# A change to a kernel

A Trainium2 kernel in raw Bass. Each change is traced through the code before it is run; then its result is given, and at the end why.

## The inputs

From the reference program:

~~~python
kernel_name = 'mk_gnn_resnorm_d4_gnn_r16_839b92'
~~~

The reference program's inputs, by name, type and shape:

~~~text
x: float32 [6250, 256]
src: int32 [106250]
dst: int32 [106250]
edge_weight: float32 [106250]
L0_gnn_w_self: float32 [256, 256]
L0_gnn_w_neigh: float32 [256, 256]
L1_gnn_W1: float32 [3, 256, 256]
L1_gnn_b1: float32 [3, 256]
L1_gnn_W2: float32 [3, 256, 256]
L1_gnn_b2: float32 [3, 256]
L1_gnn_eps: float32 [3]
L1_gnn_gamma: float32 [3, 256]
L1_gnn_beta: float32 [3, 256]
L2_gnn_W_gc: float32 [256, 256]
L2_gnn_b_gc: float32 [256]
L2_gnn_W_res: float32 [256, 256]
L2_gnn_b_res: float32 [256]
L2_gnn_Wg: float32 [256, 64]
L2_gnn_bg: float32 [64]
L2_gnn_w1: float32 [64, 256, 512]
L2_gnn_b1: float32 [64, 512]
L2_gnn_w2: float32 [64, 512, 256]
L2_gnn_b2: float32 [64, 256]
L2_gnn_gamma: float32 [256]
L2_gnn_beta: float32 [256]
L3_gnn_weight: float32 [256, 256]
L3_gnn_learnable_diag: float32 [256]
L3_gnn_bias: float32 [256]
~~~

## The kernel

This version passes the check below. Parts that the changes do not touch are left out, as marked.

~~~python
import itertools
import concourse.bass as bass
from concourse import mybir
from contextlib import ExitStack
N = 6250
E = 106250
D = 256
P = 128
NT = -(-N // P)
LAST = N - (NT - 1) * P
NPAD = NT * P
QT = 4
# ... lines 13 to 16 left out
HALF = 6
ROUND = 2 * HALF
ER = -(-EC // (2 * ROUND)) * 2
NCH = (-(-((E + (P - 1) * NT) // P) // HALF) | 1) * HALF
NH = NCH // HALF
NR = (NH + 1) // 2
EW = NCH
REC_ROWS = NCH * P + P * EW
PASSES = 6
# ... lines 26 to 37 left out
def general(nc, ctx, a, out, PS):
# ... lines 39 to 48 left out
    def dram(name, shape, dt=f32):
        return nc.dram_tensor(f"general_{name}", shape, dt, kind="Internal").ap()
# ... lines 51 to 64 left out
    B1C = sb("B1C", 2)
# ... lines 66 to 92 left out
    def bank(b, w=512, off=0):
        return PS[:, b * 512 + off:b * 512 + off + w]
# ... lines 95 to 139 left out
    s_m1 = sem("hidden_ready")
# ... lines 141 to 215 left out
        def link(self, ins):
            ins.then_inc(self.s, 1)
            self.at = self.at + 1
            self.n += 1
            wait(self.e, self.s, self.at) if self.alone else self.e.wait_ge(self.s, self.at)
            self.alone = False
        def count(self, ins):
            ins.then_inc(self.s, 1)
            self.at = self.at + 1
            self.n += 1
# ... lines 226 to 235 left out
        last = NT - (NQ - 1) * QT
# ... lines 237 to 266 left out
    def wmat(m, k):
        return WA[:, (m * 2 + k) * D:(m * 2 + k + 1) * D]
# ... lines 269 to 302 left out
        mm = nc.tensor.matmul
# ... lines 304 to 362 left out
        fn = nc.scalar.activation
# ... lines 364 to 382 left out
        for q, nt, _ in groups(act):
# ... lines 384 to 389 left out
        for q, nt, _ in groups(act):
# ... lines 391 to 472 left out
        for q, nt, _ in groups(dve):
# ... lines 474 to 482 left out
        for q, nt, _ in groups(dve, V, 6):
# ... lines 484 to 694 left out
        mm = nc.tensor.matmul
# ... lines 696 to 819 left out
        fn = nc.scalar.activation
# ... lines 821 to 854 left out
        def normalise(key, q, nt, dst, second=0):
# ... lines 856 to 931 left out
    def general_dve(dve):
        V = Steps(dve, s_dve)
# ... lines 934 to 1041 left out
        def add_half(k, i, h, more=True):
# ... lines 1043 to 1046 left out
            for j, t in enumerate(at_tile):
# ... lines 1048 to 1051 left out
                slot = h * HALF + j
# ... lines 1053 to 1067 left out
        def statistics(key, q, nt, second=0):
# ... lines 1069 to 1167 left out
WT = 18
# ... lines 1169 to 1173 left out
GC = 3
GT = WT // GC
SLOTS = 9
MORE = 3
RING = (SLOTS + MORE) // GC
RS = D + 4
CW = 3 * WT
STORED = 24
DENSE = [t for t in range(NT - 2) if t * STORED // (NT - 2) != (t + 1) * STORED // (NT - 2)]
# ... lines 1183 to 1203 stand in the diff
QB = [NT * n // QN for n in range(QN + 1)]
HEAD = QB[QA]
# ... lines 1206 to 1210 left out
XB = sorted({b for a, e in zip(QB, QB[1:]) for b in (a, (a + e + 1) // 2)} | {NT})
XN = len(XB) - 1
XA = 3
XW = max(b - a for a, b in zip(XB, XB[1:])) * P
RP = 2 * D
HST = RP + 2
PL = NT * HST
HNB = 3
# ... lines 1219 to 1221 left out
BIN = 64
BC = 26
STOREB = 21
# ... lines 1225 to 1252 stand in the diff
            taken = {e for e, *_ in ends}
            last = next(e for e in itertools.count(last) if e % GT in (1, 3) and e not in taken)
        else:
            last += (2 - last) % GT
        ends.append((last, q, "dense" if k in DENSE_PASSES else "weighted", i))
    assert len({e for e, *_ in ends}) == NT
    return sorted(ends)
SEQ = [_sequence(k) for k in range(PASSES)]
PLACE = [{tile: p for p, (_, tile, _, _) in enumerate(seq)} for seq in SEQ]
EVENTS = [{} for _ in range(PASSES)]
for _k in range(PASSES):
    for _p, (_e, _t, _, _) in enumerate(SEQ[_k]):
# ... lines 1265 to 1275 left out
REBUILD = [{} for _ in range(PASSES + 1)]
for _k in range(1, 5):
# ... lines 1278 to 1284 stand in the diff
LN_BN = 5 * NT
# ... lines 1286 to 1292 left out
assert max(COUNT_AT) < GROUPS[2]
# ... lines 1294 to 1302 stand in the diff
    f32r, u8 = mybir.dt.float32r, mybir.dt.uint8
# ... lines 1304 to 1306 left out
    with ctx:
# ... lines 1308 to 1320 left out
        def dram(name, shape, dt=f32):
            return nc.dram_tensor(name, shape, dt, kind="Internal").ap()
        frows = dram("edge_rows", (3, FLEN), i32)
        b5_dram = dram("bins_by_source", (P, 2 * NT * BC))
        tables = {0: a["x"], 5: dram("table5", (NPAD, D))}
# ... lines 1326 to 1332 stand in the diff
        ACC, Hb, X = (HH[:, n * NT * D:(n + 1) * NT * D] for n in range(3))
# ... lines 1334 to 1339 left out
        BB = -(-(WIDE_AT + XA * XW) // 8) * 8
# ... lines 1341 to 1350 left out
        TZT = sb("TZT", 2 * D)
        TM1 = sb("TM1", D)
# ... lines 1353 to 1355 left out
        B1C = sb("B1C", 2)
# ... lines 1357 to 1407 left out
        s_un = sem("bins_unpacked")
# ... lines 1409 to 1414 left out
        s_bd = sem("block_counts_moves_and_one_hots_built")
        s_bp = sem("block_ranks_begun_and_lanes_moved")
        s_oxs = sem("source_lane_one_hots_built")
        s_oxd = sem("target_lane_one_hots_built")
        s_bb = sem("block_banks_done")
        s_be = sem("block_banks_copied")
# ... lines 1421 to 1427 left out
        s_as = [sem(f"dense_tile{j}_stored") for j in range(2)]
        s_al = [sem(f"dense_part{j}_loaded") for j in range(QA)]
        s_ax = sem("dense_parts_widened")
        s_dq = sem("dense_parts_done")
# ... lines 1432 to 1444 left out
        s_m1 = sem("hidden_ready")
# ... lines 1446 to 1494 left out
        def bank(b, w=512, off=0):
            return PS[:, b * 512 + off:b * 512 + off + w]
# ... lines 1497 to 1516 left out
        HB = BB + 2 * NT * BC + 8 * WT + 3 * WT + 5 * WT // 2 + 2 * NT * (WT + 1) + 2 * NT + WT * BC * 5 // 2 + 8 * BC
# ... lines 1518 to 1520 left out
        spot, limit = [0], [PL]
        def scratch(cols, dt=f32):
            v = HH[:, spot[0]:spot[0] + cols]
            spot[0] += cols
            assert spot[0] <= limit[0]
            return v.bitcast(dt) if dt != f32 else v
        iota1 = scratch(2 * P)
        iota1b = scratch(P, bf16)
        UP = scratch(2)
        WXS = [scratch(2 * P) for _ in range(OWN)]
        WXD = [scratch(4 * P) for _ in range(OWN)]
        AW32 = [scratch(4 * P) for _ in range(OWN)]
        RAW5 = [scratch(2 * BC) for _ in range(2)]
        BINS5 = [scratch(4 * BC).rearrange("p (f c) -> p f c", f=4) for _ in range(2)]
        UNI = [scratch(BC, i32) for _ in range(3)]
        assert spot[0] <= NT * D
        OXS = [scratch(P, bf16) for _ in range(OXN)]
        OXD = [scratch(2 * P, bf16) for _ in range(OXN)]
        AST = [scratch(BC * P // 2, u8) for _ in range(2)]
# ... lines 1540 to 1545 stand in the diff
        BS = [scratch(WT), scratch(WT), bank(7, WT, 256)] + [scratch(WT) for _ in range(6)]
        BSI = [scratch(WT, i32) for _ in range(3)]
# ... lines 1548 to 1564 left out
        BINS = [scratch(4 * BC).rearrange("p (f c) -> p f c", f=4) for _ in range(2)]
# ... lines 1566 to 1591 left out
        spot[0], limit[0] = BB, AB_AT - 5 * D
# ... lines 1593 to 1617 left out
        spot[0] = 0
# ... lines 1619 to 1640 left out
            def link(self, ins):
                ins.then_inc(self.s, 1)
                self.at = self.at + 1
                self.n += 1
                wait(self.e, self.s, self.at) if self.alone else self.e.wait_ge(self.s, self.at)
                self.alone = False
# ... lines 1647 to 1678 left out
        def wmat(m, k):
            return WA[:, (m * 2 + k) * D:(m * 2 + k + 1) * D]
# ... lines 1681 to 1685 left out
        def slot_count(k, n, slot):
            return 16 * (n // RING + 1) + (16 * len(range(slot, 2 * NT, 8)) if k == 5 and slot < 8 else 0)
        def combine_count(n):
            return 16 * (len(range(n % 8 // GC, GBASE[5], RING)) + n // 8 + 1)
# ... lines 1690 to 1696 stand in the diff
        def operands_before(k, t):
# ... lines 1698 to 1706 left out
        def wait_planes(e, m, at=range(HNB)):
            for j in at:
                late = sum(by_pool(n) for n in range(j, m, HNB))
                early = len(range(j, m, HNB)) - late
                if early:
                    e.wait_ge(s_pl[j], 16 * early)
# ... lines 1713 to 1716 left out
        def hid(k, q):
            return (k - 1) * NT + q
# ... lines 1719 to 1727 left out
            return OHS[s][:, t * NE:(t + w) * NE]
# ... lines 1729 to 1735 stand in the diff
                more_made = min(made + PAIRS, known)
                if step == g:
                    return range(made, more_made)
                made = more_made
            return range(made, 2 * NT) if g >= STEPS[4] else range(0)
# ... lines 1741 to 1747 stand in the diff
                return bank(sums_bank(v), w), s_wq, NB * (v + 1)
            return bank((sparse_before(k) + i) % 2, w), s_prod, group(k, i * GT + GT - 1) + 1
        def tile_at(k, p):
# ... lines 1751 to 1758 stand in the diff
            return [(u, g - BUILD_AT[u]) for u, (of, _) in enumerate(BUILT) if of == k and 0 <= g - BUILD_AT[u] <= LASTB[k]]
        def weighted(u):
            return SUMMED.index(BUILT[u]) if BUILT[u] in SUMMED else None
        def pair_at(u, pos):
            own = BUILT[u][1] // 4
            return ([m for m in range(NB - 1) if m != own] + [NB - 1, own])[pos]
# ... lines 1765 to 1771 stand in the diff
            return 4 + (2 * ((NB * u + pos) % 2) if BUILT[u][0] == 5 else 0)
        def sums_bank(v):
# ... lines 1774 to 1779 stand in the diff
            return [b for b in range(4 * m, 4 * m + 4) if b < NT]
# ... lines 1781 to 1787 stand in the diff
        def rows_needed(k, r):
# ... lines 1789 to 1805 left out
        def _(sp):
# ... lines 1807 to 1818 left out
            def weights(k):
# ... lines 1820 to 1822 left out
                def vector(slot, src):
                    sp.dma_start(row(slot), src.partition_broadcast(P)).then_inc(s_w, 16)
# ... lines 1825 to 1859 left out
                    sp.dma_start(X0[0:LAST, (NT - 1) * D:NT * D], a["x"][(NT - 1) * P:N, :]).then_inc(s_x, 16)
# ... lines 1861 to 1866 stand in the diff
                m = new_row(k, p)
# ... lines 1868 to 1895 left out
            def widened_of(q):
# ... lines 1897 to 1906 stand in the diff
                if r == 0 and k == 1:
                    for j in range(2):
                        sp.wait_ge(s_as[j], 16 * len(range(j, ND, 2)))
# ... lines 1910 to 1916 stand in the diff
                        sp.wait_ge(s_u, nth(0, max(PLACE[0][q] for q in over)) + 1)
# ... lines 1918 to 1922 left out
            for k in range(5):
                if k in (1, 2, 3):
                    wait_planes(sp, k * NT)
# ... lines 1926 to 1938 stand in the diff
                        for q in range(QA):
                            load_quarter(k + 1, q)
                    for of, q in REFILL.get((k, g), []):
                        load_quarter(of, q)
                    if k == 0:
# ... lines 1944 to 1949 stand in the diff
# ... lines 1950 to 2000 left out
            sp.wait_ge(s_cmp, len(SPARSE[5]))
# ... lines 2002 to 2014 left out
# ... lines 2015 to 2021 stand in the diff
# ... lines 2022 to 2035 left out
        def _(pool):
# ... lines 2037 to 2052 left out
            def gather(k, g):
# ... lines 2054 to 2059 left out
                for j in range(GC):
                    c = g % GT * GC + j
                    at_rows = IDX5[:, t * WT + c:t * WT + c + 1] if k == 5 else R[:, t, 1, c:c + 1].bitcast(u32)
                    slot = n % RING * GC + j
                    dense = k in DENSE_PASSES
                    to = slot_row(k, slot, 0, RP).bitcast(f32) if dense else slot_row(k, slot, 0, D)
                    pool.indirect_dma_start(to, None, planes[k] if dense else tables[k],
                                            bass.IndirectOffsetOnAxis(ap=at_rows, axis=0)).then_inc(s_slot[slot], 16)
# ... lines 2068 to 2106 left out
        def _(pe):
# ... lines 2108 to 2121 left out
            def products(k, g):
# ... lines 2123 to 2127 left out
                for i in range(GC):
                    slot = n % RING * GC + i
                    c = g % GT * GC + i
                    pe.wait_ge(s_slot[slot], slot_count(k, n, slot))
# ... lines 2132 to 2138 left out
                    else:
                        last = mm(bank(j % 2, D), slot_pick(k, slot), slot_row(k, slot, 0, D), start=c == 0, stop=c == WT - 1)
                last.then_inc(s_prod, 1)
# ... lines 2142 to 2148 stand in the diff
                        pe.wait_ge(s_z, operands_before(*HELD[n - 2]))
                    if t == XB[x]:
                        pe.wait_ge(s_ax, e + 1)
                    if i == 0 and t % 3 == 0:
                        r = rebuilt(k, t // 3)
                        if r == 0:
                            pe.wait_ge(s_clean, 2)
                        if r == FIRST_ROWS // 3:
                            pe.wait_ge(s_clean, 3)
                        pe.wait_ge(s_rl[r % 3], 16 * (r // 3 + 1))
                    at_block = e % XA * XW + (t - XB[x]) * P
                    if k > 1:
                        last = mm(bank(5 + n % 2, RP), WIDE[:, at_block:at_block + P], plane(0, t, RP), start=t == 0, stop=t == NT - 1)
                    for m in range(2 if k == 1 else 0):
                        w = D + 2 if k == 1 and m == 1 else D
                        last = mm(bank(5 + n % 2, w), WIDE[:, at_block:at_block + P], plane(m, t, w), start=t == 0 and m == 0,
                                  stop=t == NT - 1 and m == 1, skip_group_check=True)
                    if t == XB[x + 1] - 1:
                        last.then_inc(s_dq, 1)
            def block_ranks(b, n):
                if n == 2:
                    pe.wait_ge(s_bd, 3 * b + 1)
                    mm(bank(7, NT), tri[:, :], BCNT, start=True, stop=True).then_inc(s_bp, 1)
                if n == 9:
                    pe.wait_ge(s_bd, 3 * b + 2)
# ... lines 2174 to 2177 left out
            def blocks_of(u, pos, b, sources, targets, slot):
                m, t = pair_at(u, pos), BUILT[u][1]
                spare = (slot - 1) % len(sources)
                for j in range(1 if m == NB - 1 else 2):
                    w = P if m == NB - 1 else 2 * P
                    own = 2 * m + j == t // 2
                    last = mm(bank(b, w, j * 2 * P), sources[slot][:, j * P:(j + 1) * P], targets[slot][:, j * 2 * P:j * 2 * P + w],
                              start=True, stop=not own, skip_group_check=True)
                    for c, half in ((0, 1), (1, 0), (1, 1)) if own else ():
                        o = (2 * c + half) * P
                        last = mm(bank(b, P, j * 2 * P + t % 2 * P), sources[spare][:, c * P:(c + 1) * P], targets[spare][:, o:o + P],
                                  start=False, stop=c == half == 1, skip_group_check=True)
                return last
            def count_blocks(u, pos):
                f = NB * u + pos
# ... lines 2193 to 2200 stand in the diff
                    pe.wait_ge(s_wp, f + 1)
# ... lines 2202 to 2208 stand in the diff
            def weighted_products(u, pos):
                v = weighted(u)
# ... lines 2211 to 2219 left out
                for s in sources:
                    last = mm(bank(sums_bank(v), D), AW32[f % OWN][:, s % 4 * P:(s % 4 + 1) * P], x_tile(SUMMED[v][0], s),
# ... lines 2222 to 2230 stand in the diff
                    for pos in weighted_places(u, n - 3):
# ... lines 2232 to 2238 left out
            def transposes(k, p):
# ... lines 2240 to 2243 left out
                if n:
                    pe.wait_ge(s_zt, n)
                if k in (0, 5) and n or k == 1 and p == 0:
                    pe.wait_ge(s_u, n)
                held = [TZ[:, :]]
                if k == 0:
                    held.append(tile(X0, tile_at(k, p)))
                if k == 4:
# ... lines 2252 to 2257 left out
            def hidden(k, q):
# ... lines 2259 to 2267 stand in the diff
                n = nth(k, q)
                if k in (1, 2, 3):
                    pe.wait_ge(s_m1, hid(k, q) + 1)
# ... lines 2271 to 2303 left out
                last.then_inc(s_lg, 1)
# ... lines 2305 to 2311 stand in the diff
                        products(k, g)
# ... lines 2313 to 2393 left out
            for g, j, c in chunks(pe):
# ... lines 2395 to 2401 left out
                before = slots[j]
# ... lines 2403 to 2407 left out
            for t in range(NT):
                pe.wait_ge(s_csq, t + 1)
                lanes = onesl[:, :] if t == NT - 1 else ones[:, :]
# ... lines 2411 to 2434 left out
        def _(act):
# ... lines 2436 to 2451 left out
            def operand(p):
# ... lines 2453 to 2457 left out
                fn(TZ[:, :], sums, ACT.Copy).then_inc(s_z, 1)
            def copy_transposes(k, q):
                n = nth(k, q)
                act.wait_ge(s_t, n + 1)
                if k in (1, 2, 3) and q:
                    act.wait_ge(s_mm1, hid(k, q))
# ... lines 2464 to 2466 left out
                fn(TZT[:, 0:w], bank(2, w), ACT.Copy).then_inc(s_zt, 1)
            def hidden(k, q):
                act.wait_ge(s_mm1, hid(k, q) + 1)
# ... lines 2470 to 2476 stand in the diff
                m = new_row(k, p)
# ... lines 2478 to 2489 left out
            def gate_copy(p):
                act.wait_ge(s_gate, p + 1)
                if p:
# ... lines 2493 to 2503 stand in the diff
                for pos in weighted_places(u, n - 2) if weighted(u) is not None else ():
                    f = NB * weighted(u) + pos
                    w = len(bins_of(pair_at(u, pos))) * P
                    act.wait_ge(s_bw, f + 1)
                    if f >= OWN:
                        act.wait_ge(s_wq, f - OWN + 1)
                    fn(AW32[f % OWN][:, 0:w], bank(weighted_bank(u, pos), w), ACT.Copy).then_inc(s_bwe, 1)
            def keep_bins(b):
                act.wait_ge(s_bd, 3 * b + 3)
                t = BINNED[b][1]
                new = BINS[b % 2][:, 2:4, :]
                for half in range(2):
                    lanes = slice(half * BIN, (half + 1) * BIN)
# ... lines 2517 to 2519 left out
                    if odd:
                        fn(B5[lanes, :, t, BC - 2:BC - 1], new[lanes, :, BC - 2:BC - 1], ACT.Copy)
                fn(B5[:, :, t, BC - 1:BC], new[:, :, BC - 1:BC], ACT.Copy).then_inc(s_bin, 1)
# ... lines 2523 to 2540 stand in the diff
                fn(to, to, ACT.Relu, bias=ones[:, 0:1], scale=-1.0).then_inc(s_oxs, 1)
            def weighted_one_hots(u, pos):
                fw = NB * weighted(u) + pos
                f = NB * u + pos
                act.wait_ge(s_oxs, f + 1)
                act.wait_ge(s_oxd, f + 1)
                if fw >= OWN:
                    act.wait_ge(s_bw, fw - OWN + 2)
# ... lines 2549 to 2559 left out
                    source_one_hots(u, pos)
# ... lines 2561 to 2568 stand in the diff
                    act.wait_ge(s_dq, e - XA + 1)
                lo, w = (XB[x] - QB[q]) * P, (XB[x + 1] - XB[x]) * P
                fn(WIDE[:, e % XA * XW:e % XA * XW + w], AB[n % QA][:, lo:lo + w], ACT.Copy).then_inc(s_ax, 1)
            def one_pass(k):
                for g in range(STEPS[k]):
# ... lines 2574 to 2577 left out
                    if g == 1:
                        act.wait_ge(s_w, w_count(k))
                    if k == 3 and g == 3:
                        act.wait_ge(s_deg, 2)
                    for of, e in WIDEN.get((k, g), []):
                        widen(of, e)
                    for u, n in build_step(k, g):
                        block_copies(u, n)
                    for name, p in events(k, g):
                        if name == "Z" and k == 0:
                            operand(p)
                        if name == "T":
# ... lines 2590 to 2610 left out
            fn(B1T, bank(2, 4 * NE), ACT.Copy).then_inc(s_b1c, 1)
            act.wait_ge(s_b1c, 1)
            def expert_copy_in(j, c):
# ... lines 2614 to 2616 left out
                fn(XTB[j], bank(0, D), ACT.Copy).then_inc(s_xt, 1)
# ... lines 2618 to 2620 left out
            def first_weights(c):
                wait(act, s_here_w, needs[c])
                fn(W1S[c % 2], HH[:, DS(slots[c] + W_AT, 2 * HID)], ACT.Copy).then_inc(s_w1, 1)
# ... lines 2624 to 2676 left out
        def _(dve):
# ... lines 2678 to 2700 left out
            def picks(k, g):
# ... lines 2702 to 2708 left out
                for j in range(GC):
                    c = t * WT + g % GT * GC + j
                    slot = n % RING * GC + j
# ... lines 2712 to 2719 left out
            def sort_into_bins(b, n):
                of, t = BINNED[b]
# ... lines 2722 to 2725 left out
                if n == 0:
# ... lines 2727 to 2751 left out
                    v.tensor_reduce(BCNT, ohs, AX.X, ALU.add).then_inc(s_bd, 1)
# ... lines 2753 to 2776 left out
                if n == 7:
# ... lines 2778 to 2780 left out
                    v.tensor_tensor(MVF, OHC.unsqueeze(2).broadcast_to((P, WT, 5, BC)),
                                    FLDP.rearrange("p f k -> p k f").unsqueeze(3).broadcast_to((P, WT, 5, BC)), ALU.mult).then_inc(s_bd, 1)
                if n == 10:
                    dve.wait_ge(s_bp, 2 * b + 2)
# ... lines 2785 to 2791 stand in the diff
                    moved = lambda f: bank(7, BC, 64 + f * BC)
# ... lines 2793 to 2800 stand in the diff
            def block_build(u, n):
# ... lines 2802 to 2808 stand in the diff
                    raw, bins = RAW5[i % 2], BINS5[i % 2]
# ... lines 2810 to 2816 left out
                    v.tensor_copy(bins[:, 3, :], raw[:, BC:2 * BC]).then_inc(s_un, 1)
                    dve.wait_ge(s_un, i + 1)
# ... lines 2819 to 2840 stand in the diff
                t = SPARSE[5][i]
# ... lines 2842 to 2877 left out
                if n == 5:
                    dve.wait_ge(s_cpp, i + 1)
                    moved = lambda f: bank(7, WT, 64 + f * WT)
# ... lines 2881 to 2886 left out
                    v.scalar_tensor_tensor(IDX5[:, c], PREST[:, 0:WT], float(P), moved(0), ALU.mult, ALU.add).then_inc(s_cmp, 1)
# ... lines 2888 to 2893 left out
            def one_hot(g):
# ... lines 2895 to 2900 left out
                v.tensor_tensor(OHH, LANES1[:, 0:NT].unsqueeze(1).broadcast_to((P, HCH, NT)),
                                SHIP.unsqueeze(2).broadcast_to((P, HCH, NT)), ALU.is_equal).then_inc(s_oh, 1)
            def background(k, g):
                for b, n in bin_step(k, g):
                    sort_into_bins(b, n)
                for u, n in build_step(k, g):
# ... lines 2907 to 2914 stand in the diff
                        V.link(v.tensor_scalar(OHI, SRCI, 7, None, ALU.arith_shift_right))
# ... lines 2916 to 2920 left out
                if k == 3:
# ... lines 2922 to 2925 left out
                    if g == 1:
                        dve.wait_ge(s_degq, 1)
# ... lines 2928 to 2935 stand in the diff
                        v.tensor_copy(onesb[:, :], ones[:, :])
# ... lines 2937 to 3079 left out
            def one_pass(k):
# ... lines 3081 to 3087 left out
                for g in range(STEPS[k]):
                    ahead = g + 2
# ... lines 3090 to 3117 left out
                    if k == 0 and g == GROUPS[0] - 10:
                        for j in range(2):
                            dve.wait_ge(s_as[j], 16 * len(range(j, ND, 2)))
                        dve.wait_ge(s_wq, NB * len(WEIGHTED[0]))
                        assert all(SEQ[0][PLACE[0][q]][0] + OFFSETS[0]["F"] < g for q in range(NT) if X0_AT + q * D < FIRST_ROWS * HST)
                        v.memset(PLANES3[:, 0:FIRST_ROWS, RP:HST].bitcast(f32), 1.0).then_inc(s_clean, 1)
            def block_constants():
# ... lines 3125 to 3127 left out
                V.link(v.memset(UP, 0.0))
                v.memset(UP[BIN:P, 0:1], float(P))
# ... lines 3130 to 3135 stand in the diff
                one_pass(k)
# ... lines 3137 to 3304 left out
~~~

## The check

Each version is built for the chip and then run in the instruction-level simulator with its race detector on. The run must end, and the outputs must be finite and agree with the reference within bounds. A version can fail by a data race, a semaphore race, a deadlock, NaN or inf, wrong values, a read of memory that it has not written, or a refusal by the build. The simulator fills memory that was never written with NaN and refuses most reads of bytes that still belong to an earlier tile. The race detector takes semaphore waits and drains, with what follows from them, as order. Queue order serves between TensorE's matmuls and transposes, except in the row-tile case below; on another engine it does not order a compute instruction's write after an earlier compute instruction's read, whatever the distance. It also counts as data races, when nothing orders them, two engines on one PSUM bank and 32-partition quadrant, reads included; two matmuls from different row tiles of one tiling mode into one bank and quadrant; and two Pool instructions in which different Q7 cores both read or both write the same 16 partitions, the cores being counted from each operand's start partition. A wait on an engine's compute instruction covers its earlier compute instructions. Most reads of SBUF or PSUM bytes last written under another tensor's name are refused, padding included.

## Change 1, to the kernel above

~~~diff
--- before.py
+++ after.py
@@ -1183,21 +1183,37 @@
 ND = len(DENSE)
 DENSE_PASSES = (1, 2, 3, 4)
 WEIGHTED = {0: DENSE[1:16:2], 5: sorted(DENSE[1::2] + DENSE[6:7])}
-SPARSE = [[t for t in range(NT) if t not in (DENSE if k in DENSE_PASSES else WEIGHTED[k])] for k in range(PASSES)]
+EARLY_SPARSE = [t for t in range(NT) if t not in DENSE]
+LATE = EARLY_SPARSE[2::3][:7]
+LATE4 = LATE[1::2] + LATE[:1]
+HELD_IN = {1: DENSE, 2: sorted(DENSE + LATE), 3: sorted(DENSE + LATE), 4: sorted(DENSE + LATE4)}
+STORED_AT = {t: i for i, t in enumerate(DENSE + LATE)}
+NS = len(STORED_AT)
+DBASE = [sum(len(HELD_IN[j]) for j in DENSE_PASSES if j < k) for k in range(PASSES)]
+SPARSE = [[t for t in range(NT) if t not in (HELD_IN[k] if k in DENSE_PASSES else WEIGHTED[k])] for k in range(PASSES)]
 GROUPS = [GT * len(SPARSE[k]) for k in range(PASSES)]
 GBASE = [sum(GROUPS[:k]) for k in range(PASSES + 1)]
-DSTEPS = GT * (len(SPARSE[1]) - 2)
+DSTEPS = {k: GT * (len(SPARSE[k]) - 2) for k in DENSE_PASSES}
 APART = 9
-SORTED1 = 13
+SORTED1 = 15
+APART1 = 2 * APART
+PACE1 = 16
+APART3 = 10
 SHORT = {0: 0, 1: 2, 2: 4, 3: 5, 4: 6, 5: 7, 6: 9, 8: 10, 9: 11}
-BINNED = [(0, t) for t in DENSE] + [(1 if j < SORTED1 else 3, t) for j, t in enumerate(SPARSE[1])]
-BIN_AT = [APART * i for i in range(ND)] + [3 + 11 * (i % SORTED1) for i in range(NT - ND)]
-BUILT = [(0, t) for t in DENSE] + [(5, t) for t in WEIGHTED[5]]
+UNHELD = [t for t in EARLY_SPARSE if t not in LATE]
+SORT_LATER = [t for pair in zip(LATE, UNHELD) for t in pair] + UNHELD[len(LATE):]
+assert sorted(SORT_LATER) == EARLY_SPARSE
+BINNED = [(0, t) for t in DENSE] + [(1 if j < SORTED1 else 3, t) for j, t in enumerate(SORT_LATER)]
+BIN_AT = [APART * i for i in range(ND)] + [3 + (APART * i if i < SORTED1 else APART3 * (i - SORTED1)) for i in range(NT - ND)]
+BUILT = [(0, t) for t in DENSE] + [(1, t) for t in LATE] + [(5, t) for t in WEIGHTED[5]]
+BIN_OF = [BINNED.index(b) if b in BINNED else None for b in BUILT]
 PACE = GT * (NT - len(WEIGHTED[5])) // len(WEIGHTED[5]) - 1
-BUILD_AT = [APART * i for i in range(ND)] + [PACE * i for i in range(len(WEIGHTED[5]))]
+BUILD_AT = [BIN_AT[b] for b in BIN_OF[:NS]] + [PACE * i for i in range(len(WEIGHTED[5]))]
 SUMMED = [(k, t) for k in (0, 5) for t in WEIGHTED[k]]
 NB = 13
 OXN = 12
+OXN1 = 4
+ASN1 = 2
 OWN = 3
 QN = 7
 QA = 4
@@ -1225,28 +1241,28 @@
 MCR = 120
 WBUF = 8
 PACK_AT = [1 + 25 * i // 8 for i in range(len(SPARSE[5]))]
-LASTB = {0: 26, 5: 7 + PACE}
+LASTB = {0: 26, 1: 14 + PACE1, 5: 7 + PACE}
 OFFSETS = [dict(Z=1, T=2, L=3, A=4, F=5, Q=6, F2=7, N=8, R=9, S=10)] + \
     [dict(O=-1, Z=1, T=2, H=3, L=4, F=5, Q=6, F2=7, R=8, S=9)] * 2 + \
     [dict(O=-1, Z=1, T=2, H=3, L=4, X=4, F=5, Q=6, F2=7, Q2=8, F3=9, N=9, R=10, S=11)] + \
     [dict(O=-1, Z=1, T=2, L=4, F=5, GT=6, G=8, LG=9), dict(Z=1, T=2, L=3, F=4, Q=5, F2=6, N=7)]
 STEPS = [GROUPS[k] + max(9, *OFFSETS[k].values()) for k in range(PASSES)]
-def dense_step(b):
-    return (b - HEAD) * DSTEPS // (ND * NT - HEAD) if b >= HEAD else -1
+def dense_step(k, b):
+    return (b - HEAD) * DSTEPS[k] // (len(HELD_IN[k]) * NT - HEAD) if b >= HEAD else -1
 def widened_at(k, e):
     i, x = divmod(e, XN)
     b = i * NT + XB[x]
     if b < HEAD:
         return k - 1, GROUPS[k - 1] + HEAD_AT[b] - 1
-    return k, max(0, dense_step(b) - 1)
+    return k, max(0, dense_step(k, b) - 1)
 def freed_at(k, q):
     i, n = divmod(q, QN)
     return widened_at(k, i * XN + max(x for x in range(XN) if XB[x] < QB[n + 1]))
 def _sequence(k):
     ends = [(GT * j + GT - 1, q, "sparse", j) for j, q in enumerate(SPARSE[k])]
-    for i, q in enumerate(DENSE if k in DENSE_PASSES else WEIGHTED[k]):
+    for i, q in enumerate(HELD_IN[k] if k in DENSE_PASSES else WEIGHTED[k]):
         if k in DENSE_PASSES:
-            last = dense_step((i + 1) * NT - 1)
+            last = dense_step(k, (i + 1) * NT - 1)
         else:
             last = BUILD_AT[BUILT.index((k, q))] + LASTB[k]
         if k in DENSE_PASSES:
@@ -1278,7 +1294,7 @@
     _at = 0
     for _r in range(RBG):
         _stored = max(SEQ[_k - 1][PLACE[_k - 1][t]][0] for t in range(3 * _r, min(3 * _r + 3, NT))) + OFFSETS[_k - 1]["S"]
-        _at = max(_at + 1, _stored + 2, (GROUPS[0] - 6 if _k == 1 else DSTEPS + 1) + _r)
+        _at = max(_at + 1, _stored + 2, (GROUPS[0] - 6 if _k == 1 else DSTEPS[_k - 1] + 1) + _r)
         REBUILD[_k][_at] = _r
 FIN_BN = 4 * NT
 FIN_5 = FIN_BN + NQ
@@ -1294,9 +1310,9 @@
 WIDEN = {}
 REFILL = {}
 for _k in DENSE_PASSES:
-    for _e in range(ND * XN):
+    for _e in range(len(HELD_IN[_k]) * XN):
         WIDEN.setdefault(widened_at(_k, _e), []).append((_k, _e))
-    for _q in range(QA, ND * QN):
+    for _q in range(QA, len(HELD_IN[_k]) * QN):
         REFILL.setdefault(freed_at(_k, _q - QA), []).append((_k, _q))
 def gnn(nc, a, out):
     f32, i32, u32, bf16 = mybir.dt.float32, mybir.dt.int32, mybir.dt.uint32, mybir.dt.bfloat16
@@ -1326,7 +1342,7 @@
         planes = [dram(f"planes{k}", (NPAD, RP)) if k in DENSE_PASSES else None for k in range(PASSES)]
         feats_dram = dram("features", (NPAD, D))
         ys_dram = dram("expert_outputs", (MCR * P, D))
-        a_dram = dram("dense_blocks", (ND, P, NT * P), u8)
+        a_dram = dram("dense_blocks", (NS, P, NT * P), u8)
         x2_dram = dram("second_outputs", (NPAD, D))
         base = -(-nc.sbuf_base // 32) * 32
         HH = sb("HH", 3 * NT * D)
@@ -1540,6 +1556,12 @@
         X0 = HH[:, spot[0]:spot[0] + NT * D]
         X0_AT = spot[0]
         assert X0_AT + NT * D <= PL
+        spot[0], limit[0] = HB, HB + 3 * EW
+        iota1b1 = scratch(P, bf16)
+        UP1 = scratch(2)
+        OXS1 = [scratch(P, bf16) for _ in range(OXN1)]
+        OXD1 = [scratch(2 * P, bf16) for _ in range(OXN1)]
+        AST1 = [scratch(P, u8) for _ in range(ASN1)]
         spot[0], limit[0] = BB, HB
         B5ALL = scratch(2 * NT * BC)
         B5 = B5ALL.rearrange("p (f s c) -> p f s c", f=2, s=NT)
@@ -1690,7 +1712,7 @@
         def sparse_before(k):
             return sum(len(SPARSE[j]) for j in range(k))
         GATHERED = [(k, t) for k in range(PASSES) for t in SPARSE[k]]
-        HELD = [(k, t) for k in DENSE_PASSES for t in DENSE]
+        HELD = [(k, t) for k in DENSE_PASSES for t in HELD_IN[k]]
         def gathered(k, g):
             j = sparse_before(k) + g // GT
             return j, GATHERED[j][1]
@@ -1729,7 +1751,7 @@
         def earlier(t):
             return PREV[:, t * NE:(t + 1) * NE]
         def lanes_at(g):
-            free = range(DSTEPS, STEPS[4])
+            free = range(DSTEPS[4], STEPS[4])
             made = 0
             for step in free:
                 known = 2 * max([RANKED[p + 1] for p in range(NT) if SEQ[4][p][0] + OFFSETS[4]["LG"] < step] + [0])
@@ -1741,7 +1763,7 @@
         def total(k, p, w=D):
             _, q, kind, i = SEQ[k][p]
             if kind == "dense":
-                n = (k - 1) * ND + i
+                n = DBASE[k] + i
                 return bank(5 + n % 2, w), s_dq, XN * (n + 1)
             if kind == "weighted":
                 v = SUMMED.index((k, q))
@@ -1751,8 +1773,8 @@
             return SEQ[k][p][1]
         def events(k, g):
             return sorted(EVENTS[k].get(g, []), key=lambda e: (e[1], OFFSETS[k][e[0]]))
-        def blocks(g):
-            return [b for b in range(HEAD, ND * NT) if dense_step(b) == g]
+        def blocks(k, g):
+            return [b for b in range(HEAD, len(HELD_IN[k]) * NT) if dense_step(k, b) == g]
         def head_blocks(x):
             return [b for b in range(HEAD) if HEAD_AT[b] == x]
         def build_step(k, g):
@@ -1765,7 +1787,14 @@
         def places(n, steps=NB):
             return [pos for pos in range(NB) if pos * steps // NB == n]
         def one_hot_places(u, n):
-            return places(n - 9, APART) if BUILT[u][0] == 0 else places(n - 4, PACE)
+            return counted(u, n - 9) if BUILT[u][0] < 5 else places(n - 4, PACE)
+        def counted(u, n):
+            return places(n, {0: APART, 1: PACE1}[BUILT[u][0]]) if BUILT[u][0] < 5 else []
+        def parts_stored(j, before):
+            return 16 * (len(range(j, ND, 2)) + len(range(j, before, ASN1)))
+        def ring_at(u, pos):
+            f = NB * u + pos
+            return (f % OXN, OXN) if BUILT[u][0] == 0 else ((f - NB * ND) % OXN1, OXN1)
         def weighted_places(u, n):
             return places(n - 11) if BUILT[u][0] == 0 else places(n - 5, PACE)
         def weighted_bank(u, pos):
@@ -1774,6 +1803,8 @@
             return 3 + (2 * (v % 2) if SUMMED[v][0] == 5 else 0)
         def x_tile(k, t):
             return tile(X0 if k == 0 else X, t)
+        def hidden_bank(k, b):
+            return bank(2, P, D + b * P) if k == 1 else bank(3, P, b * P)
         def layer_bank(k):
             return 4 if k in DENSE_PASSES else 2
         def bins_of(m):
@@ -1781,7 +1812,7 @@
         def weighted_pairs(f):
             return sum(weighted(n // NB) is not None for n in range(max(f, 0)))
         def bin_step(k, g):
-            return [(b, SHORT.get(g - BIN_AT[b], -1) if k == 0 else g - BIN_AT[b])
+            return [(b, SHORT.get(g - BIN_AT[b], -1) if k < 2 else g - BIN_AT[b])
                     for b, (of, _) in enumerate(BINNED) if of == k and 0 <= g - BIN_AT[b] <= 11]
         def compaction(c):
             return [(i, c - PACK_AT[i]) for i in range(len(SPARSE[5])) if 0 <= c - PACK_AT[i] <= 5]
@@ -1861,6 +1892,12 @@
             def store_block(i):
                 sp.wait_ge(s_be, NB * (i + 1))
                 sp.dma_start(a_dram[i], AST[i % 2][:, 0:NT * P]).then_inc(s_as[i % 2], 16)
+            def store_part(u, pos):
+                f = NB * (u - ND) + pos
+                m = pair_at(u, pos)
+                w = len(bins_of(m)) * P
+                sp.wait_ge(s_be, NB * u + pos + 1)
+                sp.dma_start(a_dram[u][:, m * 512:m * 512 + w], AST1[f % ASN1][:, 0:w]).then_inc(s_as[f % ASN1], 16)
             def store_row(k, p):
                 q = tile_at(k, p)
                 rows = slice(q * P, (q + 1) * P)
@@ -1897,10 +1934,14 @@
                 return sum(b < QB[q + 1] for b in XB[:-1])
             def load_quarter(k, a):
                 i, q = divmod(a, QN)
-                n = (k - 1) * ND * QN + a
+                n = DBASE[k] * QN + a
                 if n >= QA:
                     sp.wait_ge(s_ax, XN * ((n - QA) // QN) + widened_of((n - QA) % QN))
                 w = (QB[q + 1] - QB[q]) * P
+                i = STORED_AT[HELD_IN[k][i]]
+                if k == 2 and q == 0 and i >= ND:
+                    for j in range(ASN1):
+                        sp.wait_ge(s_as[j], parts_stored(j, NB * len(LATE)))
                 sp.dma_start(AB[n % QA][:, 0:w], a_dram[i][:, QB[q] * P:QB[q + 1] * P]).then_inc(s_al[n % QA], 16)
             def load_rows(k, r):
                 n = rebuilt(k, r)
@@ -1910,7 +1951,7 @@
                     sp.wait_ge(s_wq, NB * len(WEIGHTED[0]))
                 wait_planes(sp, rows_needed(k, r))
                 if r == 0 and k > 1:
-                    sp.wait_ge(s_dq, XN * ND * (k - 1))
+                    sp.wait_ge(s_dq, XN * DBASE[k])
                 if k == 1:
                     over = [q for q in range(NT) if X0_AT + q * D < (3 * r + 3) * HST and X0_AT + (q + 1) * D > 3 * r * HST]
                     if over:
@@ -1926,13 +1967,13 @@
                 if k == 4:
                     for j in range(2):
                         sp.wait_ge(s_fe[j], 16 * len(range(j, NT, 2)))
-                if k == 1:
+                if k == 2:
                     sp.wait_ge(s_clean, 4)
                     sp.dma_start(SRCI[0:EP, 0:EC], a["src"].rearrange("(p c) -> p c", c=EC)).then_inc(s_in, 16)
                 if k == 3:
                     sp.wait_ge(s_hist, NHG)
                 for g in range(STEPS[k]):
-                    if k < 4 and g == (GROUPS[0] - 8 if k == 0 else DSTEPS):
+                    if k < 4 and g == (GROUPS[0] - 8 if k == 0 else DSTEPS[k]):
                         if k == 0:
                             for j in range(2):
                                 sp.wait_ge(s_as[j], 16 * len(range(j, ND, 2)))
@@ -1944,6 +1985,10 @@
                         for i, n in build_step(0, g):
                             if n == STOREB:
                                 store_block(i)
+                    if k == 1:
+                        for u, n in build_step(1, g):
+                            for pos in counted(u, n - 13):
+                                store_part(u, pos)
                     for name, p in events(k, g):
                         if name == "O" and k == 4:
                             load_own(k, p)
@@ -2015,7 +2060,7 @@
             for g in range(STEPS[5]):
                 for u, n in build_step(5, g):
                     if n == 0:
-                        v = u - ND
+                        v = u - NS
                         if v >= 2:
                             sp.wait_ge(s_un, v - 1)
                         load_bins(RAW5[v % 2], BUILT[u][1], v % 2)
@@ -2142,7 +2187,7 @@
             def dense(k, found):
                 for b in found:
                     i, t = divmod(b, NT)
-                    n = (k - 1) * ND + i
+                    n = DBASE[k] + i
                     x = next(x for x in range(XN) if XB[x] <= t < XB[x + 1])
                     e = XN * n + x
                     if t == 0 and n >= 2:
@@ -2193,8 +2238,11 @@
                 pe.wait_ge(s_oxs, f + 1)
                 pe.wait_ge(s_oxd, f + 1)
                 if f >= 2:
-                    pe.wait_ge(s_be, f - 1)
-                blocks_of(u, pos, 5 + f % 2, OXS, OXD, f % OXN).then_inc(s_bb, 1)
+                    pe.wait_ge(s_be, f - 1 if BUILT[u][0] == 0 else f)
+                if BUILT[u][0] == 0:
+                    blocks_of(u, pos, 5 + f % 2, OXS, OXD, f % OXN).then_inc(s_bb, 1)
+                else:
+                    blocks_of(u, pos, 3, OXS1, OXD1, ring_at(u, pos)[0]).then_inc(s_bb, 1)
             def weighted_blocks(u, pos):
                 f = NB * weighted(u) + pos
                 if BUILT[u][0] == 0:
@@ -2202,7 +2250,7 @@
                 else:
                     pe.wait_ge(s_oxs, NB * u + pos + 1)
                     pe.wait_ge(s_oxd, NB * u + pos + 1)
-                ahead = 2 if BUILT[u][0] == 5 and pos + NB * (u - ND) >= 2 else 1
+                ahead = 2 if BUILT[u][0] == 5 and pos + NB * (u - NS) >= 2 else 1
                 if f >= ahead:
                     pe.wait_ge(s_bwe, f + 1 - ahead)
                 blocks_of(u, pos, weighted_bank(u, pos), WXS, WXD, f % OWN).then_inc(s_bw, 1)
@@ -2222,9 +2270,8 @@
                               start=pos == 0 and s == sources[0], stop=pos == NB - 1 and s == sources[-1], skip_group_check=True)
                 last.then_inc(s_wq, 1)
             def block_build(u, n):
-                if BUILT[u][0] == 0:
-                    for pos in places(n - 11, APART):
-                        count_blocks(u, pos)
+                for pos in counted(u, n - 11):
+                    count_blocks(u, pos)
                 if weighted(u) is not None:
                     for pos in weighted_places(u, n - 1):
                         weighted_blocks(u, pos)
@@ -2259,9 +2306,11 @@
                 pe.wait_ge(s_zt, nth(k, q) + 1)
                 if hid(k, q):
                     pe.wait_ge(s_m1, hid(k, q))
+                if k == 2 and q == 0:
+                    pe.wait_ge(s_be, NB * NS)
                 for b in range(2):
                     for d in range(2):
-                        last = mm(bank(3, P, b * P), wmat(0, d)[:, b * P:(b + 1) * P], TZT[:, d * P:(d + 1) * P],
+                        last = mm(hidden_bank(k, b), wmat(0, d)[:, b * P:(b + 1) * P], TZT[:, d * P:(d + 1) * P],
                                   start=d == 0, stop=d == 1)
                 last.then_inc(s_mm1, 1)
             def layer(k, q):
@@ -2305,7 +2354,7 @@
             def one_pass(k):
                 for g in range(STEPS[k]):
                     if k in DENSE_PASSES:
-                        dense(k, blocks(g))
+                        dense(k, blocks(k, g))
                     if k < 4 and g >= GROUPS[k]:
                         dense(k + 1, head_blocks(g - GROUPS[k]))
                     if g < GROUPS[k]:
@@ -2470,7 +2519,7 @@
                 if hid(k, q):
                     act.wait_ge(s_mm, nth(k, q))
                 for b in range(2):
-                    last = fn(TM1[:, b * P:(b + 1) * P], bank(3, P, b * P), ACT.Relu, bias=B1C[:, b:b + 1])
+                    last = fn(TM1[:, b * P:(b + 1) * P], hidden_bank(k, b), ACT.Relu, bias=B1C[:, b:b + 1])
                 last.then_inc(s_m1, 1)
             def normalise(k, p):
                 q = tile_at(k, p)
@@ -2493,11 +2542,16 @@
                     act.wait_ge(s_lg, p)
                 fn(TM1[:, :], bank(3, D), ACT.Copy).then_inc(s_gatec, 1)
             def block_copies(u, n):
-                for pos in places(n - 12, APART) if BUILT[u][0] == 0 else ():
+                for pos in counted(u, n - 12):
                     f = NB * u + pos
                     m = pair_at(u, pos)
                     w = len(bins_of(m)) * P
                     act.wait_ge(s_bb, f + 1)
+                    if BUILT[u][0] == 1:
+                        j = (f - NB * ND) % ASN1
+                        act.wait_ge(s_as[j], parts_stored(j, f - NB * ND))
+                        fn(AST1[j][:, 0:w], bank(3, w), ACT.Copy).then_inc(s_be, 1)
+                        continue
                     if pos == 0 and u >= 2:
                         act.wait_ge(s_as[u % 2], 16 * (u // 2))
                     fn(AST[u % 2][:, m * 512:m * 512 + w], bank(5 + f % 2, w), ACT.Copy).then_inc(s_be, 1)
@@ -2523,18 +2577,19 @@
             def source_one_hots(u, pos):
                 f = NB * u + pos
                 m = pair_at(u, pos)
-                if BUILT[u][0] == 0:
+                if BUILT[u][0] < 5:
+                    slot, deep = ring_at(u, pos)
                     if pos == 0:
-                        act.wait_ge(s_bd, 3 * u + 3)
-                    if f >= OXN:
-                        act.wait_ge(s_bb, f - OXN + 2)
-                    to, lanes = OXS[f % OXN], BINS[u % 2]
+                        act.wait_ge(s_bd, 3 * BIN_OF[u] + 3)
+                    if f >= deep:
+                        act.wait_ge(s_bb, f - deep + 2)
+                    to, lanes = (OXS if BUILT[u][0] == 0 else OXS1)[slot], BINS[BIN_OF[u] % 2]
                 else:
                     if pos == 0:
-                        act.wait_ge(s_un, u - ND + 1)
+                        act.wait_ge(s_un, u - NS + 1)
                     fw = NB * weighted(u) + pos
                     act.wait_ge(s_bw, fw - OWN + 2)
-                    to, lanes = WXS[fw % OWN], BINS5[(u - ND) % 2]
+                    to, lanes = WXS[fw % OWN], BINS5[(u - NS) % 2]
                 for j in range(2):
                     last = fn(to[:, j * P:(j + 1) * P], iota[:, :], ACT.Square, bias=lanes[:, 1, 2 * m + j:2 * m + j + 1], scale=-1.0)
                 S.link(last)
@@ -2561,8 +2616,8 @@
             def widen(k, e):
                 i, x = divmod(e, XN)
                 q = next(q for q in range(QN) if QB[q] <= XB[x] < QB[q + 1])
-                n = (k - 1) * ND * QN + i * QN + q
-                e += (k - 1) * ND * XN
+                n = DBASE[k] * QN + i * QN + q
+                e += DBASE[k] * XN
                 if XB[x] == QB[q]:
                     act.wait_ge(s_al[n % QA], 16 * (n // QA + 1))
                 if e >= XA:
@@ -2785,7 +2840,7 @@
                     bins = BINS[b % 2]
                     if b >= 2:
                         dve.wait_ge(s_bin, b - 1)
-                        dve.wait_ge(s_oxs, NB * min(b - 1, ND))
+                        dve.wait_ge(s_oxs, NB * sum(early in BIN_OF for early in range(b - 1)))
                         before = [u for u in range(min(b - 1, ND)) if weighted(u) is not None]
                         if before:
                             dve.wait_ge(s_wp, NB * len(before))
@@ -2793,8 +2848,9 @@
                     V.link(v.tensor_copy(bins[:, 3, :], moved(2)))
                     V.link(v.tensor_tensor(bins[:, 3, :], bins[:, 3, :], moved(3), ALU.add))
                     V.link(v.tensor_tensor(bins[:, 3, :], bins[:, 3, :], moved(4), ALU.add))
-                    if of == 0:
-                        v.tensor_scalar(bins[:, 0, :], moved(0), UP[:, t % 2:t % 2 + 1], None, ALU.add)
+                    if b in BIN_OF:
+                        up = UP if of == 0 else UP1
+                        v.tensor_scalar(bins[:, 0, :], moved(0), up[:, t % 2:t % 2 + 1], None, ALU.add)
                         v.tensor_scalar(bins[:, 1, :], moved(1), -1.0, None, ALU.add)
                     V.link(v.tensor_scalar(bins[:, 2, :], moved(0), float(t * P - 1), 256.0, ALU.add, ALU.mult))
                     v.tensor_tensor(bins[:, 2, :], bins[:, 2, :], moved(1), ALU.add).then_inc(s_bd, 1)
@@ -2802,7 +2858,7 @@
                 of, t = BUILT[u]
                 v_ = weighted(u)
                 if of == 5 and n == 2:
-                    i = u - ND
+                    i = u - NS
                     dve.wait_ge(s_raw[i % 2], raw_count(i % 2, i))
                     if i >= 2:
                         dve.wait_ge(s_oxs, NB * (u - 1))
@@ -2819,22 +2875,24 @@
                 for pos in one_hot_places(u, n):
                     f = NB * u + pos
                     m = pair_at(u, pos)
-                    if of == 0:
+                    if of < 5:
+                        slot, deep = ring_at(u, pos)
                         if pos == 0:
-                            dve.wait_ge(s_bd, 3 * u + 3)
-                        if f >= OXN:
-                            dve.wait_ge(s_bb, f - OXN + 2)
-                        if weighted_pairs(f - OXN + 1):
+                            dve.wait_ge(s_bd, 3 * BIN_OF[u] + 3)
+                        if f >= deep:
+                            dve.wait_ge(s_bb, f - deep + 2)
+                        if of == 0 and weighted_pairs(f - OXN + 1):
                             dve.wait_ge(s_wp, weighted_pairs(f - OXN + 1))
+                        targets, ramp = (OXD, iota1b) if of == 0 else (OXD1, iota1b1)
                     else:
                         fw = NB * v_ + pos
                         dve.wait_ge(s_bw, fw - OWN + 2)
                     for j in range(2):
                         c = slice(2 * m + j, 2 * m + j + 1)
-                        if of == 0:
-                            last = v.tensor_scalar(OXD[f % OXN][:, j * 2 * P:(j + 1) * 2 * P], iota1b, BINS[u % 2][:, 0, c], None, ALU.is_equal)
+                        if of < 5:
+                            last = v.tensor_scalar(targets[slot][:, j * 2 * P:(j + 1) * 2 * P], ramp, BINS[BIN_OF[u] % 2][:, 0, c], None, ALU.is_equal)
                         else:
-                            last = v.tensor_scalar(WXD[fw % OWN][:, j * 2 * P:(j + 1) * 2 * P], iota1, BINS5[(u - ND) % 2][:, 0, c], BINS5[(u - ND) % 2][:, 3, c],
+                            last = v.tensor_scalar(WXD[fw % OWN][:, j * 2 * P:(j + 1) * 2 * P], iota1, BINS5[(u - NS) % 2][:, 0, c], BINS5[(u - NS) % 2][:, 3, c],
                                                    ALU.is_equal, ALU.mult)
                     last.then_inc(s_oxd, 1)
             def compact(i, n):
@@ -2907,8 +2965,11 @@
                     block_build(u, n)
                 if k == 5 and g == 0:
                     block_constants()
-                if k == 1:
+                if k == 2:
                     if g == 0:
+                        dve.wait_ge(s_bb, NB * NS)
+                        for j in range(ASN1):
+                            dve.wait_ge(s_as[j], parts_stored(j, NB * len(LATE)))
                         v.memset(SRCI, -1).then_inc(s_clean, 1)
                     if g == 3:
                         dve.wait_ge(s_in, 16)
@@ -2928,8 +2989,8 @@
                         V.link(v.reciprocal(RIN[:, :], RIN[:, :]))
                         v.reciprocal(ROUT[:, :], ROUT[:, :]).then_inc(s_deg, 1)
                 if k == 4:
-                    if g == DSTEPS:
-                        dve.wait_ge(s_dq, XN * ND * 4)
+                    if g == DSTEPS[4]:
+                        dve.wait_ge(s_dq, XN * (DBASE[4] + len(HELD_IN[4])))
                     lane_one_hots(lanes_at(g))
                     if g == 2:
                         v.tensor_copy(trib[:, :], tri[:, :])
@@ -3130,6 +3191,8 @@
                 V.link(v.memset(UP[0:BIN, 1:2], float(P)))
             v.memset(BADV[:, :], 0.0)
             block_constants()
+            v.tensor_copy(iota1b1, iota1)
+            V.link(v.tensor_copy(UP1, UP))
             for g in range(2):
                 picks(0, g)
             for k in range(5):
~~~

### Trace

1. Hunks in diff order.
- Constants: `EARLY_SPARSE`, `LATE`, `HELD_IN`, `STORED_AT`, `NS`, `DBASE`; `DSTEPS` per pass; sort and build schedules; `OXN1`, `ASN1`.
- `LASTB[1]`, `dense_step(k, b)`, `_sequence`, `REBUILD`, `WIDEN`, `REFILL`: schedule indices.
- `a_dram` grows to `NS` blocks; new scratch in `HB..HB+3*EW`: `iota1b1`, `UP1`, `OXS1`, `OXD1`, `AST1`.
- `HELD`, `lanes_at`, `total`, `blocks`: lists and steps become per pass; in `total` the index becomes `DBASE[k] + i`.
- `counted`, `parts_stored`, `ring_at`, `hidden_bank` (bank 2 columns 256..511 in pass 1), `bin_step` with `SHORT` for k < 2.
- SP: `store_part` on `s_as`; `load_quarter` waits for it; the `SRCI` load moves to pass 2.
- PE: pass-1 counts in bank 3; `s_be` wait before pass-2 hidden; the dense index.
- ACT and DVE: pass-1 one-hots, copies into `AST1`, `widen`, bins, the `SRCI` memset in pass 2, the constants' copies.

2. Sizes. NT = 49. `DENSE` counts the crossings of t*24//47 over 47 tiles, so ND = 24. `EARLY_SPARSE` has 25 tiles; `LATE` takes positions 2, 5, ..., 20, giving 7; NS = 31. `HELD_IN` has 24, 31, 31, 28 tiles for passes 1 to 4. `SPARSE` has 41, 25, 18, 18, 21, 36. `DBASE` = 0, 0, 24, 55, 86, 114. `DSTEPS` = 138, 96, 96, 114. HEAD = QB[4] = 28.

3. Scratch: EW = 882, so the limit is 2646 columns. 128 + 2 + 4*128 + 4*256 + 2*128 = 1922, which fits. `iota1b1` and `UP1` are written by DVE after `block_constants()`, whose last `V.link` covers its writes; the new `V.link` covers both copies. What else lives at HB before pass 2 is left out. The `SRCI` memset waits for `s_bb` NB*NS and both `s_as` counts, closing PE reads and stores.

4. Does pass-1 hidden in bank 2 meet a transpose? PE transpose p+1 writes bank 2 while ACT may read hidden p there. Ends are 1, 3 or 5 mod 6, so at least 2 apart. T(p+1) is then no earlier than e+4, the step of L(p). Events sort by p, so L(p) goes first, with `pe.wait_ge(s_m1, hid(k, q) + 1)`. The ACT read has ended. The Trainium skill calls a PE write against an ACT read of one bank and quadrant a collision; this wait prevents it.

5. Bank 3 in pass 1: `s_be >= f` lets each count in only after the previous copy; `pe.wait_ge(s_be, NB * NS)` precedes pass-2 hidden. Pass-0 sums there were read before `s_z`, which transposes need.

6. Pass-1 build: `LATE[j]` starts at 3 + 18j. One-hots run at offsets 9 to 24, products 11 to 26, copies 12 to 27, stores 13 to 28, within LASTB 30. The last begins at 111 and ends by 139. BINS reuse: block ND+2 reaches stage 10 at step 21 + 8 = 29 and waits for `s_oxs` NB*25, the last of which belongs to step 26. Row 3 is written with links before row 0, so DVE's own reads are covered too. The pass-5 indices move from ND to NS consistently.

7. Dense pace. PE's `dense` has `if t == 0 and n >= 2: pe.wait_ge(s_z, operands_before(*HELD[n - 2]))`. Does a denser pass 2 put this wait ahead of its own producer? In pass 2, `dense_step` = (b-28)*96 // 1491.
Held tile 0 ends at b = 48: 1920//1491 = 1, end 1. Held tile 1 ends at b = 97: 6624//1491 = 4; `e % GT in (1, 3)` moves it to 7. Sparse tile 0 ends at 5. So the sequence is p0 at 1, p1 (sparse) at 5, p2 (held tile 1) at 7.
Held tile 3 starts at b = 147: 119*96 = 11424, //1491 = 7. Here n = 24 + 3 = 27 and HELD[25] is held tile 1, that is p2. Both use bank 5 + 1 = 6, so the wait must count Z(p2); otherwise the bank would be overwritten unread. The body of `operands_before` is left out, but that reuse fixes the count.

8. Events in pass 2 use Z=1, T=2. Z(p2) stands at step 8, T(p1) at step 5 + 2 = 7. PE's loop begins each step with `dense(k, blocks(k, g))`, and events come afterwards. PE therefore blocks at the head of step 7 before it has issued T(p1).

9. Can Z(p2) run without T(p1)? Both operands use `TZ`: `held = [TZ[:, :]]` carries no slot index, and the operand write is to `TZ[:, :]`. Z(p2) overwrites what T(p1) must read, so it must be after T(p1). The writer's wait for passes 1 to 4 is left out; without it there would be a write over an unread operand instead.
The cycle is: PE at dense step 7 waits for Z(p2); Z(p2) waits for T(p1); T(p1) stands behind that wait on PE's queue. A semaphore wait at the head of PE's stream lets nothing later pass. The LDWEIGHTS pull-ahead that the Trainium skill's TensorE page describes is silicon reordering of weights around matmuls in flight and cannot issue T(p1).

10. Did the earlier pace avoid it? With 24 held tiles and 138 steps, the step per tile is 49*138/1148 = 5.89. Tile i's raw end is floor(5.89i + 2.40) and tile i+2 starts at floor(5.89i + 8.41), a gap of about 6. Rounding costs at most 3 and Z one more, so Z falls before. Pass 1 keeps these numbers. In pass 2 the gap is about 3.2, which rounding and Z together exceed. A second place: held tile 3 has raw end 10, moved to 13, Z at 14; tile 5 starts at floor(13.97) = 13. The fault repeats.

11. Other places. Pass-3 sorting at spacing 10 puts stage 10 of b before stage 0 of b+1 in program order, and `bin_step` gives all engines the same order. `load_quarter` waits for pass-1 stores on the first late tile's first quarter. `COUNT_AT` is left out; whether it stays below GROUPS[2] = 108 cannot be formed.

12. Forecast: pass 1 should run, then the kernel should stall at PE step 7 of pass 2, on every schedule, since the cycle is fixed by program order. Slots left out around HB and `COUNT_AT` are only possible faults. The expected first failure is a deadlock.

Verdict before the run: it deadlocks (chance of passing: 8 in 100).

### Result

The version deadlocked.

~~~text
DeadlockException: Deadlock detected!
simulate(): machine quiescent with 43 timeline(s) still parked — deadlock:
  core 0 I-24002: parked on SemWait { wait: SyncWait { sync_type: semaphore, id: 149, ant_name: Some("block_banks_copied"), wait_mode: sem_ge_imm, wait_value: Some(315), wait_reg: None }, receive_overhead_ns: 29 }
  co
~~~

## Trying a fix

The cut message shows a wait for `block_banks_copied` (`s_be`) at 315. It fits PE's fourth product of the first late tile (312 + 3), pass 1 step 17, whose new `f` wait needs ACT's third copy in step 17. Ahead of that copy stands `widen(1, 53)`: block 186, `dense_step` 18, needing `s_dq` 51, whose last block 178 also has `dense_step` 18. PE cannot reach step 18, so both stop. Bank 3 holds one product, so the wait must stay; ACT must copy before it widens. In pass 2 the same slip stands in the trace's steps 7 to 9: block 147 at step 7 needs the operand at step 8. Passes 2 and 3 need a pace of three steps per tile, in phase with their result slots.

~~~diff
--- before.py
+++ after.py
@@ -1249,4 +1249,6 @@
 STEPS = [GROUPS[k] + max(9, *OFFSETS[k].values()) for k in range(PASSES)]
 def dense_step(k, b):
+    if b >= HEAD and k in (2, 3):
+        return 2 + (b - HEAD) * GT // (2 * NT)
     return (b - HEAD) * DSTEPS[k] // (len(HELD_IN[k]) * NT - HEAD) if b >= HEAD else -1
 def widened_at(k, e):
@@ -2635,8 +2637,8 @@
                     if k == 3 and g == 3:
                         act.wait_ge(s_deg, 2)
+                    for u, n in build_step(k, g):
+                        block_copies(u, n)
                     for of, e in WIDEN.get((k, g), []):
                         widen(of, e)
-                    for u, n in build_step(k, g):
-                        block_copies(u, n)
                     for name, p in events(k, g):
                         if name == "Z" and k == 0:
~~~

Each copy now needs only products and stores of earlier steps, so PE can pass its bank-3 wait and release the widening. In passes 2 and 3 held tile i ends at step 3i + 3, takes slot 3i + 3 or 3i + 4, and tile i + 2 starts at 3i + 6, after the operand; the last block is at 93, below 96. The moved schedule may upset left-out assertions or rebuild order, and the histogram's later input or scratch near `HB` may hide another fault. Chance of passing: 57 in 100.

The patched version deadlocked.

~~~text
DeadlockException: Deadlock detected!
simulate(): machine quiescent with 13 timeline(s) still parked — deadlock:
  Core 0: ACT waits for PE, PE waits for DVE, DVE waits for ACT.
  The program has branches, so an instruction said to be still to come may never run.
  Core 0: ACT is stuck at I-61707 (Activation, kernel.py:2628): dense_parts_done (Sem167) is 840 and must be >= 841. PE I-33946 (Matmult, kernel.py:2208) would add 1, but comes 4 instructions after I-33942, where PE is stuck; 755 more instructions would add to it.
  Core 0: PE is stuck at I-33942 (EventSemaphore, just before kernel.py:2208): operands_ready (Sem188) is 152 and must be >= 153. DVE I-8
~~~

### A second try, on top of the first

The first fault is gone: passes 1 and 2 now run, and another shows. `s_dq` 840 is 14 x 60, so PE waits before held tile 5 of pass 3. Its operand count 153 is 147 + 6: held tile 3, ending at 13, operand at DVE step 14. The message says that DVE waits for ACT; its number is cut off, so likely for an ACT event of that step. ACT is stuck ahead of its events: piece 843 starts at block 256, `dense_step` 15, so `widened_at` puts it in step 14, yet it needs 841, made in PE step 15. Widening must stand in the step of its product. Pass 4 has a near case: held tile 2 ends at 13, while tile 4 starts at 14, its operand's step.

~~~diff
--- before.py
+++ after.py
@@ -1251,4 +1251,6 @@
     if b >= HEAD and k in (2, 3):
         return 2 + (b - HEAD) * GT // (2 * NT)
+    if b >= HEAD and k == 4:
+        return (b - HEAD) * 4 // NT
     return (b - HEAD) * DSTEPS[k] // (len(HELD_IN[k]) * NT - HEAD) if b >= HEAD else -1
 def widened_at(k, e):
@@ -1257,5 +1259,5 @@
     if b < HEAD:
         return k - 1, GROUPS[k - 1] + HEAD_AT[b] - 1
-    return k, max(0, dense_step(k, b) - 1)
+    return k, max(0, dense_step(k, b) - (k < 3))
 def freed_at(k, q):
     i, n = divmod(q, QN)
~~~

ACT step 14 now reaches its events before widening for step 15, so DVE can make the operand. Quarters are still loaded a step ahead, since 24 blocks exceed a step's 17. In pass 4 four steps per tile give ends of odd step, operands at least one step before their bank's next tile, and a last block at 109, below 114. The moved pass-4 ends may disturb left-out ranking or assertions, and scratch near `HB` or the later histogram is still unproved. Chance of passing: 62 in 100.

The patched version passed the check.

The patched version passes (not run on a chip), so the three-engine stall of pass 3 is gone. It cures both cycles seen. Widening ahead of the dense step is given up in passes 3 and 4, except for the head blocks, and so is the spread over all of `DSTEPS` in passes 2 to 4. The new paces of passes 2 and 4 had no run alone, so "Passes 2 and 3 need a pace of three steps per tile" says more than the runs show. The first message, as cut, names no engine for its wait at 315; the cycle through `widen` and the copy is read from the code. In pass 1 the first patch changed only ACT's order of copy and widening, and pass 1 then ran, which bears that cycle out. "Widening must stand in the step of its product" is too wide: passes 1 and 2 ran with it a step ahead. The ACT event that DVE waits for was guessed from left-out lines. The slot rule in `_sequence` is another place to mend.

## Why change 1 failed

On in-order queues, a wait on another engine's next step may stand only behind everything that engine needs to get there. The old kernel widened as late in pass 1, but `BUILT` held only passes 0 and 5, so no PE count there waited on a copy. At about six steps a held tile, operands came well before their bank's reuse. The Trainium skill calls ScalarE's queue strict FIFO, so a chip should hang too (not run).

The trace in hindsight. The outcome was reached by a wrong cause. Steps 7 to 9 decided it with a pass-2 cycle that the run never reached. Its operand waits are left out, so it is likely but not shown by a run: the first patch changed that pace before pass 2 was reached. In the patched version held tile 1 still ends at 7, but tile 3 starts at 9, after the operand's step 8. The pass-3 stall of the first try, over a bank's reuse, is of the kind that those steps looked for, under a pace that the try had set.

Step 12, "pass 1 should run", is false: the PE stalls at step 17 of pass 1. Step 5 quoted the deciding `s_be >= f` wait without following the copy behind `widen`.

Step 6, "offsets 9 to 24", "11 to 26", "12 to 27", "13 to 28": 12*16//13 = 14, so they end at 23, 25, 26, 27; the last build ends at 138, so "ends by 139" still holds.

Step 11's `COUNT_AT` doubt is settled: the kernel was built. The scratch around `HB` raised no fault in the passing run.

To carry over. When a change adds a cross-engine handshake to a loop step, list what already stands ahead of it on each in-order queue in that step, and check whether any such wait needs the other engine's next step. Do the same when a change alters the pace of a loop that has such waits.
